# A change to a kernel

A Trainium2 kernel in raw Bass. Each change is traced through the code before it is run; then its result is given, and at the end why.

## The inputs

From the reference program:

~~~python
kernel_name = 'mk_conv_attn_hybrid_d2_conv_nchw96_8a6215'
~~~

The reference program's inputs, by name, type and shape:

~~~text
x: float32 [16, 96, 64, 64]
L0_conv_in_proj_w: float32 [384, 96]
L0_conv_conv2d_w: float32 [192, 1, 3, 3]
L0_conv_m_in_proj_w: float32 [384, 192]
L0_conv_m_conv1d_w: float32 [192, 1, 3]
L0_conv_m_conv1d_b: float32 [192]
L0_conv_m_x_proj_w: float32 [44, 192]
L0_conv_m_dt_proj_w: float32 [192, 12]
L0_conv_m_dt_proj_b: float32 [192]
L0_conv_m_A_log: float32 [192, 16]
L0_conv_m_D: float32 [192]
L0_conv_m_out_proj_w: float32 [192, 192]
L0_conv_out_proj_w: float32 [96, 192]
L1_attn_w1: float32 [192, 96]
L1_attn_bn1_gamma: float32 [192]
L1_attn_bn1_beta: float32 [192]
L1_attn_bn1_mean: float32 [192]
L1_attn_bn1_var: float32 [192]
L1_attn_r: float32 [192, 192]
L1_attn_i: float32 [192, 192]
L1_attn_rb: float32 [192]
L1_attn_ib: float32 [192]
L1_attn_w2: float32 [96, 192]
L1_attn_bn2_gamma: float32 [96]
L1_attn_bn2_beta: float32 [96]
L1_attn_bn2_mean: float32 [96]
L1_attn_bn2_var: float32 [96]
L1_ffn_W1: float32 [384, 96]
L1_ffn_b1: float32 [384]
L1_ffn_W2: float32 [96, 384]
L1_ffn_b2: float32 [96]
~~~

## The kernel

This version passes the check below. Parts that the changes do not touch are left out, as marked.

~~~python
import concourse.bass as bass
from concourse import mybir
from contextlib import ExitStack
F32 = mybir.dt.float32
BF16 = mybir.dt.bfloat16
F16 = mybir.dt.float16
F8 = mybir.dt.float8e5
ALU = mybir.AluOpType
ACT = mybir.ActivationFunctionType
B, C, H, W = 16, 96, 64, 64
L = H * W
DI = 2 * C
NS = 16
G = B // 2
TC = 512
NCH = L // TC
RUNS = G * NCH
HALO = (TC // W + 2) * (W + 2)
# ... lines 19 to 22 left out
class Steps:
    def __init__(self, sem, names):
        self.sem, self.names = sem, names.split()
    def after(self, run, name):
        return run * len(self.names) + (self.names.index(name) + 1)
def wait(eng, sem, value):
    if isinstance(value, int) and value <= 0:
        return
    eng.wait_ge(sem, value)
def stand_apart(eng, passed):
    eng.sem_inc(passed, 1)
def wait_step(eng, steps, run, name):
    wait(eng, steps.sem, steps.after(run, name))
def group_norm_stage(nc, x, group_mean, xn):
    CB = 512
    with ExitStack() as ctx:
        def sb(name, shape, dt=F32):
            return ctx.enter_context(nc.sbuf_tensor(name, shape, dt))
# ... lines 41 to 55 left out
        passed = ctx.enter_context(nc.semaphore("gn_passed"))
# ... lines 57 to 61 left out
        V = Steps(ctx.enter_context(nc.semaphore("gn_dve")), "stats mv gm dev vv rs norm")
# ... lines 63 to 66 left out
        def _(sp):
            sp.dma_start(gmat[:, :], group_mean).then_inc(s_const, 16)
            with sp.Fori(0, G) as g:
# ... lines 70 to 78 left out
        def _(dve):
            dve.wait_ge(s_zero, 2)
            with dve.Fori(0, G) as g:
                for b in range(2):
# ... lines 83 to 88 left out
                    stand_apart(dve, passed)
# ... lines 90 to 93 left out
                    nc.vector.tensor_tensor(dev[:, b, :], mv[:, b, 0:1], gm[:, b, :], ALU.subtract).then_inc(V.sem, 1)
                    wait_step(dve, V, r, "dev")
                    nc.vector.scalar_tensor_tensor(vv[:, b, :], dev[:, b, :], dev[:, b, :], mv[:, b, 1:2],
                                                   ALU.mult, ALU.add).then_inc(V.sem, 1)
# ... lines 98 to 101 left out
                    nc.vector.tensor_scalar(padded[:, b, 1:H + 1, 1:W + 1],
                                            xg[:, b, :].rearrange("c (h w) -> c h w", h=H),
                                            gm[:, b, :], rs[:, b, :], ALU.subtract, ALU.mult).then_inc(V.sem, 1)
        @block.tensor
        def _(pe):
            pe.wait_ge(s_const, 16)
            with pe.Fori(0, G) as g:
# ... lines 109 to 115 left out
        def _(act):
            act.wait_ge(s_zero, 2)
            with act.Fori(0, G) as g:
# ... lines 119 to 129 left out
def scan_stage(nc, xn, w, delta):
    with ExitStack() as ctx:
        def sb(name, shape, dt=F32):
            return ctx.enter_context(nc.sbuf_tensor(name, shape, dt))
        def sem(name):
            return ctx.enter_context(nc.semaphore(name))
# ... lines 136 to 138 left out
        wm = sb("wm", [128, 2, 6, 128])
        wmo = sb("wmo", [128, 6, 128])
        wout = sb("wout", [128, 3, C])
        xpw = sb("xpw", [128, 3, C])
        dtw = sb("dtw", [C, 3, 128])
# ... lines 144 to 147 left out
        keep = sb("keep", [128, RUNS])
        xin = sb("xin", [C, 2, 2, HALO])
        dt_ = sb("dt", [128, 2, 3, TC])
        dtx = sb("dtx", [128, 2, 3, TC])
        xs = sb("xs", [128, 2, 3, TC])
        zs = sb("zs", [128, 2, 3, TC])
        gs = sb("gs", [128, 2, 3, TC])
        bc = sb("bc", [C, 2, 2, TC], BF16)
        keepcol = sb("keepcol", [128, 2, 1])
        xa = sb("xa", [128, 3, TC])
        xh = sb("xh", [128, 3, TC + 2])
        ab = sb("ab", [128, 3, TC])
        lg = sb("lg", [128, 3, TC])
        xp = sb("xp", [C, TC])
        parts = sb("parts", [64, 3, TC], BF16)
        rest = sb("rest", [64, TC])
# ... lines 164 to 170 left out
        ot = sb("ot", [C, 2, TC])
        ps_b = ctx.enter_context(nc.psum_tensor("ps_b", [128, 2, TC], F32))
        ps_c = ctx.enter_context(nc.psum_tensor("ps_c", [128, 2, TC], F32))
        ps_y = ctx.enter_context(nc.psum_tensor("ps_y", [128, 2, TC], F32))
        ps_pp = ctx.enter_context(nc.psum_tensor("ps_pp", [128, 2, TC], F32))
        bank_a, bank_b = ps_pp[:, 0, :], ps_pp[:, 1, :]
        s_w = sem("weights_in")
        s_set = sem("setup_done")
        passed = sem("passed")
        with nc.Block() as block:
            @block.sync
            def _(sp):
                todo = [(win, "win"), (wgate, "wgate"), (wm, "wm"), (wmo, "wmo"), (wout, "wout"), (xpw, "xpw"),
                        (dtw, "dtw"), (cols, "cols"), (a_neg, "a_log"), (sel, "sel"), (ident, "ident"), (keep, "keep")]
                for tile, name in todo:
                    dims = " ".join("abcd"[:len(tile.shape) - 1])
                    flat = tile[:] if len(tile.shape) == 2 else tile[:].rearrange(f"p {dims} -> p ({dims})")
                    sp.dma_start(flat, w[name]).then_inc(s_w, 16)
                for k in range(3):
                    sp.dma_start(taps[:, :, k, :], w["conv"][k:k + 1].to_broadcast([C, 9, 128])).then_inc(s_w, 16)
                sp.wait_ge(s_w, 15 * 16)
            @block.vector
            def _(dve):
                dve.wait_ge(s_w, 15 * 16)
                for t in range(9):
                    nc.vector.tensor_tensor(taps[:, t, :, :], taps[:, t, :, :], win[:, :, :], ALU.mult)
                nc.vector.memset(hst[:, :], 0.0)
                nc.vector.memset(xh[:, :, :], 0.0)
            @block.scalar
            def _(act):
                act.wait_ge(s_w, 15 * 16)
                av = a_neg[:, :, :]
                nc.scalar.activation(av, av, ACT.Exp).then_inc(s_set, 1)
                act.wait_ge(s_set, 1)
                nc.scalar.mul(av, av, -1.0).then_inc(s_set, 1)
        xin_in = sem("xin_in")
        bc_in = sem("bc_in")
        stored = sem("stored")
        b_ready = sem("b_ready")
        c_ready = sem("c_ready")
        y_summed = sem("y_summed")
        da_ready = sem("da_ready")
        c_copied = sem("c_copied")
        u_ready = sem("u_ready")
        h_ready = sem("h_ready")
        hst_kept = sem("hst_kept")
        y_out = sem("y_out")
        p_ready = sem("p_ready")
# ... lines 219 to 274 stand in the diff
                    tap = n % 9
# ... lines 276 to 287 stand in the diff
                        return mm(out, weights[:, 1 + tile, :], src[:, 2, :], False, True)
                    mm(out, weights[:, 3, :], src[:, 0, :], True, False)
                    mm(out, weights[:, 4, :], src[:, 1, :], False, False)
                    return mm(out, weights[:, 5, :], src[:, 2, :], False, True)
                def gate(out, par, tile):
                    win_ = xin[:, par, :, :].rearrange("c b (h w) -> c b h w", w=W + 2)
                    if tile < 2:
# ... lines 295 to 301 stand in the diff
                        if S:
                            tile, n = s // 8, 2 * (s % 8)
                            if s == 0:
                                pe.wait_ge(bc_in, r * 96 + 96)
                            wait(pe, u_ready, U)
                            for j in range(2):
                                ins = mm(ps_b[:, j, :], sel[:, tile, n + j, :], bc[:, par, 0, :], True, True)
                            ins.then_inc(b_ready, 1)
                            wait(pe, c_copied, U)
                            for j in range(2):
                                ins = mm(ps_c[:, j, :], sel[:, tile, n + j, :], bc[:, par, 1, :], True, True)
                            ins.then_inc(c_ready, 1)
                        if (S and s >= 2) or (post and s < 2):
                            late = s < 2
                            rr, pv, sv = (r - 1, 1 - par, s + UN - 2) if late else (r, par, s - 2)
                            tile, first, last = sv // 8, sv % 8 == 0, sv % 8 == 7
                            if first:
                                wait(pe, y_out, rr * 3 + (tile - 1))
                            wait(pe, ps_ready, U - 1)
# ... lines 321 to 408 stand in the diff
                        if S:
                            tile, n = s // 8, 2 * (s % 8)
                            if n == 0:
                                wait_step(act, PO, r, f"d{tile}")
                            wait(act, h_ready, U - 1)
                            for j in range(2):
                                ins = nc.scalar.activation(da[:, s % 2, j, :], dt_[:, par, tile, :], ACT.Exp,
                                                           scale=a_neg[:, tile, n + j:n + j + 1])
                            ins.then_inc(da_ready, 1)
                            wait(act, c_ready, U + 1)
# ... lines 419 to 479 stand in the diff
                def keep_states(U, sv, pv):
# ... lines 481 to 487 stand in the diff
                        if pre and s == 0:
                            nc.vector.tensor_copy(keepcol[:, nx, :], keep_v[:, t, k, :]).then_inc(DV.sem, 1)
                            wait_step(dve, DV, i1, "keep")
                            wait_step(dve, DV, i1 - 1, "c2")
                            nc.vector.tensor_scalar(xh[:, :, 0:2], xh[:, :, TC:TC + 2], keepcol[:, nx, :], None, ALU.mult)\
                              .then_inc(DV.sem, 1)
# ... lines 494 to 500 stand in the diff
                            wait(dve, da_ready, U + 1)
                            wait(dve, p_ready, U - 1)
                            wait(dve, u_ready, U + 1)
                            wait(dve, hst_kept, U - (UN - 1))
                            for j in range(2):
                                ins = nc.vector.tensor_tensor_scan(
                                    h[:, s % 2, j, :], da[:, s % 2, j, :], u[:, s % 2, j, :],
                                    hst[:, 2 * s + j:2 * s + j + 1], ALU.mult, ALU.add)
                            ins.then_inc(h_ready, 1)
                            if s >= 1 and pre:
                                keep_states(U - 1, s - 1, par)
                        if s == 0 and S and not (isinstance(r, int) and r == 0):
                            keep_states(U - 1, UN - 1, 1 - par)
                        for tile, at, mine in ((0, 10, S), (1, 18, S), (2, 2, post)):
                            if s == at and mine:
                                rr, pv = (r, par) if tile < 2 else (r - 1, 1 - par)
                                wait(dve, y_summed, rr * UN + 8 * (tile + 1))
# ... lines 518 to 531 stand in the diff
                                nc.vector.tensor_scalar(o, xh[:, n, 2:TC + 2], cols[:, n, 2:3], None, ALU.mult)\
                                  .then_inc(DV.sem, 1)
                                wait_step(dve, DV, i1, f"a{n}")
                                nc.vector.scalar_tensor_tensor(o, xh[:, n, 1:TC + 1], cols[:, n, 1:2], o,
                                                               ALU.mult, ALU.add).then_inc(DV.sem, 1)
# ... lines 537 to 552 stand in the diff
            @block.gpsimd
# ... lines 554 to 560 stand in the diff
                        if S:
                            wait(pool, h_ready, U + 1)
                            wait(pool, c_copied, U + 1)
                            wait(pool, ps_ready, U)
                            tt(p[:, :, :], h[:, s % 2, :, :], cc[:, s % 2, :, :], ALU.mult).then_inc(p_ready, 1)
                            wait(pool, p_ready, U + 1)
                            wait(pool, y_summed, U - 1)
                            tt(ps[:, s % 2, :], p[:, 0, :], p[:, 1, :], ALU.add).then_inc(ps_ready, 1)
                        for tile, at, mine in ((0, 10, S), (1, 18, S), (2, 2, post)):
                            if s == at and mine:
                                rr, pv = (r, par) if tile < 2 else (r - 1, 1 - par)
                                wait(pool, y_out, rr * 3 + (tile + 1))
                                wait_step(pool, AC, rr, f"zs{tile}")
# ... lines 574 to 598 stand in the diff
                                tt(a, ab[:, n, :], a, ALU.subtract).then_inc(PO.sem, 1)
                                wait_step(pool, PO, i1, f"e{n}")
# ... lines 601 to 608 stand in the diff
        sp.dma_start(tile, src).then_inc(sem, 16)
    return 16 * len(pairs)
def spectrum_in_stage(nc, x, delta, w, spec):
    with ExitStack() as ctx:
        def sb(name, shape, dt=F32):
            return ctx.enter_context(nc.sbuf_tensor(name, shape, dt))
        def sem(name):
            return ctx.enter_context(nc.semaphore(name))
        def pb(name, shape):
            return ctx.enter_context(nc.psum_tensor(name, shape, F32))
        xt = sb("b1_xt", [C, 2, L])
        dl = sb("b1_dl", [C, 2, NCH, TC])
        tn = sb("b1_tn", [C, L])
        tp = sb("b1_tp", [C + 1, NF, NF])
        lv = sb("b1_lv", [C, L])
        sq = sb("b1_sq", [C, 2, TC])
        h0 = sb("b1_h0", [128, NF // 2, DI])
        fa = sb("b1_fa", [128, NF // 2, DI])
        cen = sb("b1_cen", [C, C])
        avg = sb("b1_avg", [C, C])
# ... lines 629 to 638 left out
        stored = sem("b1_stored")
# ... lines 640 to 647 left out
        def _(sp):
# ... lines 649 to 651 left out
            with sp.Fori(0, G) as g:
# ... lines 653 to 659 left out
                for b in range(2):
                    r = g * 2 + b
                    sp.wait_ge(fcopied, r * 12 + 12)
                    for par in range(2):
                        for ri in range(2):
                            p0 = 64 * par + 32 * ri
                            sp.dma_start(spec[g, ri, :, par::2, b, :], fa[p0:p0 + 32, :, :]).then_inc(stored, 16)
            sp.wait_ge(stored, B * 64)
        @block.gpsimd
        def _(pool):
# ... lines 670 to 672 left out
            with pool.Fori(0, G) as g:
# ... lines 674 to 678 left out
        def _(dve):
# ... lines 680 to 682 left out
            nc.vector.tensor_tensor(bn[:, 0, :], bn[:, 0, :], bn[:, 3, :], ALU.mult).then_inc(s_set, 1)
            dve.wait_ge(s_set, 5)
            nc.vector.tensor_tensor(w1[0:C, :], w1[0:C, :], bn[0:C, 0, :], ALU.mult).then_inc(s_set, 1)
            nc.vector.tensor_tensor(bn[:, 2, :], bn[:, 2, :], bn[:, 0, :], ALU.mult).then_inc(s_set, 1)
            dve.wait_ge(s_set, 7)
            nc.vector.tensor_tensor(w1[C:C + 1, :], bn[C:C + 1, 1, :], bn[C:C + 1, 2, :], ALU.subtract).then_inc(s_set, 1)
            with dve.Fori(0, G) as g:
                for b in range(2):
# ... lines 691 to 697 left out
                    nc.vector.tensor_tensor(tp[0:C, :, :].rearrange("p b a -> p a b"),
                                            tn[:, :].rearrange("p (a b) -> p a b", a=NF),
                                            lv[:, :].rearrange("p (a b) -> p a b", a=NF), ALU.mult).then_inc(normed, 1)
                    dve.wait_ge(stored, r * 64)
# ... lines 702 to 706 left out
        def _(act):
# ... lines 708 to 710 left out
            with act.Fori(0, G) as g:
# ... lines 712 to 735 left out
        def _(pe):
            pe.wait_ge(s_w, 5 * 16)
            pe.wait_ge(s_set, 8)
            with pe.Fori(0, G) as g:
                for b in range(2):
# ... lines 741 to 762 left out
                    for j in range(16):
# ... lines 764 to 767 left out
                        for a in range(2):
                            n2 = 2 * (2 * j + a)
                            ins = nc.tensor.matmul(ps_h[:, j % 2, a * DI:(a + 1) * DI], tp[:, n2:n2 + 2, :], w1[:, :],
                                                   start=True, stop=True)
                        ins.then_inc(hid, 1)
# ... lines 773 to 781 left out
def spectrum_mix_stage(nc, spec, w, back):
# ... lines 783 to 785 left out
    with ExitStack() as ctx:
        def sb(name, shape, dt=F32):
            return ctx.enter_context(nc.sbuf_tensor(name, shape, dt))
        def sem(name):
            return ctx.enter_context(nc.semaphore(name))
        at = sb("b2_at", [128, 4, K8, N2])
        dt_ = sb("b2_dt", [128, 4, K8, N2])
# ... lines 793 to 800 left out
        Z = sb("b2_z", [128, 2, N2])
        ps_r = ctx.enter_context(nc.psum_tensor("b2_ps_r", [128, 2, TC], F32))
        ps_i = ctx.enter_context(nc.psum_tensor("b2_ps_i", [128, 2, TC], F32))
        ps_d = ctx.enter_context(nc.psum_tensor("b2_ps_d", [128, 2, TC], F32))
        s_w = sem("b2_w_in")
        loaded = [sem(f"b2_loaded{q}") for q in range(4)]
        stored = [sem(f"b2_stored{q}") for q in range(4)]
# ... lines 808 to 849 left out
        def _(pe):
            pe.wait_ge(s_w, 144)
            with pe.Fori(0, G) as g:
                for i in range(NE + 2):
# ... lines 854 to 862 left out
                    if i >= 2:
# ... lines 864 to 870 left out
                        ins = nc.tensor.matmul(ps_d[:, bank, 0:N2], inv[:, e, :], Z[:, e % 2, :],
# ... lines 872 to 877 left out
        def _(dve):
            dve.wait_ge(s_w, 144)
            c1, c2 = (coef[:, j, :, :].rearrange("p b c -> p (b c)") for j in range(2))
# ... lines 881 to 918 left out
def output_stage(nc, x, delta, back, w, out):
    JG = 8
    with ExitStack() as ctx:
        def sb(name, shape, dt=F32):
            return ctx.enter_context(nc.sbuf_tensor(name, shape, dt))
        def sem(name):
            return ctx.enter_context(nc.semaphore(name))
        def pb(name, shape):
            return ctx.enter_context(nc.psum_tensor(name, shape, F32))
# ... lines 928 to 965 left out
        dl_in, stored = sem("b3_dl_in"), sem("b3_stored")
        passed = sem("b3_passed")
# ... lines 968 to 1118 left out
        def _(pe):
            pe.wait_ge(s_w, 160)
            pe.wait_ge(s_setv, 7)
            def mm(out_, lhsT, rhs, start=True, stop=True):
                return nc.tensor.matmul(out_, lhsT, rhs, start=start, stop=stop)
            with pe.Fori(0, G) as g:
                for b in range(2):
                    r = g * 2 + b
                    pe.wait_ge(dd_in[b], g * 64 + 64)
                    for j in range(JG + 1):
                        if j < JG:
                            pe.wait_ge(y0, r * JG + j)
                            pe.wait_ge(y1, r * JG + j)
                            for hf in range(2):
                                for a in range(4):
                                    ins = mm(ps_y[:, hf, a * 128:(a + 1) * 128],
# ... lines 1135 to 1152 left out
                    for k in range(NCH + 1):
# ... lines 1154 to 1161 left out
                        if k < NCH:
# ... lines 1163 to 1165 left out
                            for m in range(3):
                                ins = mm(ps_g[:, :], wq2[:, m, :], h8[:, m, :], m == 0, m == 2)
# ... lines 1168 to 1178 left out
def _constants(np, bf16):
# ... lines 1180 to 1185 left out
    keep = np.ones((128, RUNS))
# ... lines 1187 to 1227 left out
def _layouts(np, a):
# ... lines 1229 to 1231 left out
    def mix(m):
        t = m.T
        o = np.zeros((128, 6, 128), f)
        o[:, 0] = t[:128, :128]
        o[:64, 1] = t[128:, :128]
        o[64:, 2] = t[128:, :128]
        o[:, 3, :64] = t[:128, 128:]
        o[:, 4, 64:] = t[:128, 128:]
        o[:64, 5, :64] = t[128:, 128:]
        o[64:, 5, 64:] = t[128:, 128:]
        return o
# ... lines 1243 to 1264 left out
    xp = np.zeros((128, 3, C), f)
    for b in range(2):
        for dst, src, n in ((16 * b, 12, 16), (32 + 16 * b, 28, 16), (64 + 16 * b, 0, 12)):
# ... lines 1268 to 1310 left out
~~~

## The check

Each version is built for the chip and then run in the instruction-level simulator with its race detector on. The run must end, and the outputs must be finite and agree with the reference within bounds. A version can fail by a data race, a semaphore race, a deadlock, NaN or inf, wrong values, a read of memory that it has not written, or a refusal by the build. The simulator fills memory that was never written with NaN and refuses most reads of bytes that still belong to an earlier tile.

## Change 1, to the kernel above

~~~diff
--- before.py
+++ after.py
@@ -203,7 +203,7 @@
                 nc.scalar.activation(av, av, ACT.Exp).then_inc(s_set, 1)
                 act.wait_ge(s_set, 1)
                 nc.scalar.mul(av, av, -1.0).then_inc(s_set, 1)
-        xin_in = sem("xin_in")
+        xin_in = [sem("xin_in_even"), sem("xin_in_odd")]
         bc_in = sem("bc_in")
         stored = sem("stored")
         b_ready = sem("b_ready")
@@ -219,56 +219,59 @@
         ps_ready = sem("ps_ready")
         yz_ready = sem("yz_ready")
         T = range(3)
-        PE = Steps(sem("pe_pre"), "cv0 cv1 cv2 xm0 xm1 xm2 xp dt0 dt1 dt2 z0 z1 z2 g0 g1 g2")
-        AC = Steps(sem("act_pre"), "xa0 xa1 xa2 xm0 xm1 xm2 xs0 xs1 xs2 ab0 re0 ab1 re1 ab2 re2 "
-                                   "ex0 ex1 ex2 ln0 ln1 ln2 zs0 zs1 zs2 gs0 gs1 gs2")
-        DV = Steps(sem("dve_pre"), "keep hist a0 b0 c0 a1 b1 c1 a2 b2 c2 xp m0 m1 m2")
-        PO = Steps(sem("pool_pre"), "hi r1 mid r2 lo e0 l0 d0 x0 e1 l1 d1 x1 e2 l2 d2 x2")
+        PE = Steps(sem("pe_pre"), "xm0 xm1 xm2 xp dt0 dt1 dt2 z0 z1 z2 g0 g1 g2")
+        AC = Steps(sem("act_pre"), "xm0 xm1 xm2 xs0 xs1 xs2 hi ab0 re0 ab1 re1 ab2 re2 "
+                                   "ex0 ex1 ex2 mid zs0 zs1 zs2 gs0 gs1 gs2 ln0 ln1 ln2 lo")
+        PC = Steps(sem("pe_conv"), "cv0 cv1 cv2")
+        AX = Steps(sem("act_conv"), "xa0 xa1 xa2")
+        DV = Steps(sem("dve_pre"), "keep hist a0 b0 c0 a1 b1 c1 a2 b2 c2 xp m0 m1 m2 x0 x1 x2")
+        PO = Steps(sem("pool_pre"), "r1 r2 e0 l0 d0 e1 l1 d1 e2 l2 d2")
         PEQ = Steps(sem("pe_post"), "mo0 mo1 mo2 op0 op1")
         DVQ = Steps(sem("dve_post"), "yg0 yg1 yg2")
         ACQ = Steps(sem("act_post"), "ot0 ot1")
-        def flags(run_first, S, pre, post):
-            return S, pre, post
         def all_runs(eng, body):
-            body(-1, 1, 0, 0, False, True, False)
-            body(0, 0, 0, 1, True, True, False)
-            with eng.Fori(0, (RUNS - 2) // 2) as t:
+            body(-2, 0, 0, 0, True, False, False, False)
+            body(-1, 1, 0, 1, True, True, False, False)
+            body(0, 0, 1, 0, True, True, True, False)
+            with eng.Fori(0, (RUNS - 4) // 2) as t:
                 for k in range(2):
-                    body(t * 2 + (k + 1), (k + 1) % 2, t + 1, k, True, True, True)
-            body(RUNS - 1, 1, 0, 0, True, False, True)
-            body(RUNS, 0, 0, 0, False, False, True)
+                    body(t * 2 + (k + 1), (k + 1) % 2, t + (3 + k) // 2, (3 + k) % 2, True, True, True, True)
+            body(RUNS - 3, 1, RUNS // 2 - 1, 1, True, True, True, True)
+            body(RUNS - 2, 0, 0, 0, False, True, True, True)
+            body(RUNS - 1, 1, 0, 0, False, False, True, True)
+            body(RUNS, 0, 0, 0, False, False, False, True)
         xin_v = xn.rearrange("(t k) b c n -> t k c b n", k=2)
         delta_v = delta.rearrange("(t k) b c n -> t k c b n", k=2)
         with nc.Block() as block:
             @block.sync
             def _(sp):
-                def body(r, par, t, k, S, pre, post):
+                def body(r, par, t, k, conv, pre, S, post):
                     i1, q = r + 1, r - 1
+                    if conv:
+                        wait_step(sp, PE, r, "g2")
+                        sp.dma_start(xin[:, par, :, :], xin_v[t, k]).then_inc(xin_in[k], 16)
                     if pre:
-                        nx = 1 - par
-                        wait_step(sp, PE, i1 - 2, "g2")
-                        sp.dma_start(xin[:, nx, :, :], xin_v[t, k]).then_inc(xin_in, 16)
-                        wait_step(sp, PO, i1, "lo")
+                        wait_step(sp, AC, i1, "lo")
                         stand_apart(sp, passed)
                         wait(sp, c_ready, UN * (i1 - 1))
                         for m in range(3):
                             for j in range(2):
-                                sp.dma_start(bc[32 * m:32 * m + 32, nx, j, :],
+                                sp.dma_start(bc[32 * m:32 * m + 32, 1 - par, j, :],
                                              parts[32 * j:32 * j + 32, m, :]).then_inc(bc_in, 16)
                     if post:
                         wait_step(sp, ACQ, q, "ot1")
-                        tq, kq = out_index(q, t, k)
-                        sp.dma_start(delta_v[tq, kq], ot[:, :, :]).then_inc(stored, 16)
-                def out_index(q, t, k):
-                    if isinstance(q, int):
-                        return q // 2, q % 2
-                    return t - 1, k
+                        if isinstance(q, int):
+                            sp.dma_start(delta_v[q // 2, q % 2], ot[:, :, :]).then_inc(stored, 16)
+                        else:
+                            sp.dma_start(delta_v[t - 2 + (k + 1) // 2, 1 - k], ot[:, :, :]).then_inc(stored, 16)
+                sp.sem_inc(stored, 16)
                 all_runs(sp, body)
-                sp.wait_ge(stored, RUNS * 16)
+                sp.wait_ge(stored, RUNS * 16 + 16)
             @block.tensor
             def _(pe):
                 def mm(out, lhsT, rhs, start, stop):
                     return nc.tensor.matmul(out, lhsT, rhs, start=start, stop=stop)
+                CONV_AT = [0, 0, 3, 6, 9, 12, 15, 18, 22, 26, 30, 33, 36]
                 def conv_product(par, n):
                     tile = min(n // 9, 2)
                     b = n // 9 if tile < 2 else (n - 18) // 9
@@ -276,12 +279,12 @@
                     dy, dx = tap // 3, tap % 3
                     win_ = xin[:, par, b, :].rearrange("c (h w) -> c h w", w=W + 2)
                     group = tile if tile == 0 else (0 if tile == 1 else 1 + b)
-                    out = (bank_a, bank_b, bank_a)[tile]
+                    out = (bank_b, bank_a, bank_b)[tile]
                     first = n in (0, 9, 18)
                     last = n in (8, 17, 35)
                     ins = mm(out, taps[:, tap, group, :], win_[:, dy:dy + ROWS, dx:dx + W], first, last)
                     if last:
-                        ins.then_inc(PE.sem, 1)
+                        ins.then_inc(PC.sem, 1)
                 def mix(out, weights, src, tile):
                     if tile < 2:
                         mm(out, weights[:, 0, :], src[:, tile, :], True, False)
@@ -295,7 +298,7 @@
                         return mm(out, wgate[:, 0, :], win_[:, tile, 1:1 + ROWS, 1:1 + W], True, True)
                     mm(out, wgate[:, 1, :], win_[:, 0, 1:1 + ROWS, 1:1 + W], True, False)
                     return mm(out, wgate[:, 2, :], win_[:, 1, 1:1 + ROWS, 1:1 + W], False, True)
-                def body(r, par, t, k, S, pre, post):
+                def body(r, par, t, k, conv, pre, S, post):
                     i1, q, nx = r + 1, r - 1, 1 - par
                     for s in range(UN):
                         U = r * UN + s
@@ -321,88 +324,88 @@
                             mm(ps_y[:, (3 * pv + tile) % 2, :], ident[:, :], ps[:, sv % 2, :], first, last)\
                                 .then_inc(y_summed, 1)
                         if pre:
-                            if s < 9:
-                                if s == 0:
-                                    pe.wait_ge(xin_in, i1 * 16 + 16)
-                                    wait_step(pe, AC, i1 - 1, "gs1")
-                                for n in range(4 * s, 4 * s + 4):
-                                    if n == 9:
-                                        wait_step(pe, AC, i1 - 1, "gs2")
-                                    if n == 18:
-                                        wait_step(pe, AC, i1, "xa0")
-                                    conv_product(nx, n)
-                            if s == 10:
-                                wait_step(pe, AC, i1, "xa2")
+                            if s == 1:
+                                wait_step(pe, AX, i1, "xa2")
                                 mix(bank_a, wm[:, 0], xa, 0).then_inc(PE.sem, 1)
-                            if s == 11:
+                                mix(bank_b, wm[:, 0], xa, 1).then_inc(PE.sem, 1)
+                            if s == 2:
                                 wait_step(pe, AC, i1, "xm0")
-                                mix(bank_a, wm[:, 0], xa, 1).then_inc(PE.sem, 1)
-                                if post:
-                                    wait_step(pe, DVQ, q, "yg1")
-                                mix(bank_b, wm[:, 0], xa, 2).then_inc(PE.sem, 1)
-                            if s == 15:
-                                wait_step(pe, AC, i1, "xs2")
-                                for n in T:
-                                    ins = mm(bank_b[0:C, :], xpw[:, n, :], xs[:, nx, n, :], n == 0, n == 2)
-                                ins.then_inc(PE.sem, 1)
-                            if s == 17:
-                                wait_step(pe, DV, i1, "xp")
-                                mm(bank_b, dtw[:, 0, :], xp[:, :], True, True).then_inc(PE.sem, 1)
-                                if post:
-                                    wait_step(pe, ACQ, q, "ot1")
-                                mm(bank_a, dtw[:, 1, :], xp[:, :], True, True).then_inc(PE.sem, 1)
-                            if s == 18:
-                                wait_step(pe, AC, i1, "re0")
-                                mm(bank_b, dtw[:, 2, :], xp[:, :], True, True).then_inc(PE.sem, 1)
-                            if s == 19:
-                                wait_step(pe, AC, i1, "re1")
-                                mix(bank_a, wm[:, 1], xa, 0).then_inc(PE.sem, 1)
-                            if s == 20:
-                                wait_step(pe, AC, i1, "re2")
-                                mix(bank_b, wm[:, 1], xa, 1).then_inc(PE.sem, 1)
-                            if s == 21:
-                                wait_step(pe, AC, i1, "zs0")
-                                mix(bank_a, wm[:, 1], xa, 2).then_inc(PE.sem, 1)
-                            if s == 22:
-                                wait_step(pe, AC, i1, "zs1")
-                                gate(bank_b, nx, 0).then_inc(PE.sem, 1)
-                                wait_step(pe, AC, i1, "zs2")
-                                gate(bank_a, nx, 1).then_inc(PE.sem, 1)
-                            if s == 23:
-                                wait_step(pe, AC, i1, "gs0")
-                                gate(bank_b, nx, 2).then_inc(PE.sem, 1)
+                                mix(bank_a, wm[:, 0], xa, 2).then_inc(PE.sem, 1)
                         if post:
-                            if s == 9:
+                            if s == 4:
                                 pe.wait_ge(yz_ready, r * 3)
-                                if pre:
-                                    wait_step(pe, AC, i1, "xa1")
-                                else:
-                                    wait_step(pe, AC, RUNS - 1, "gs2")
-                                mix(bank_b, wmo, zs[:, nx], 0).then_inc(PEQ.sem, 1)
-                            if s == 10:
-                                wait_step(pe, DVQ, q, "yg0")
-                                mix(bank_b, wmo, zs[:, nx], 1).then_inc(PEQ.sem, 1)
-                            if s == 12:
                                 if pre:
                                     wait_step(pe, AC, i1, "xm1")
                                 else:
+                                    wait_step(pe, AC, RUNS - 1, "gs2")
                                     wait_step(pe, ACQ, q - 1, "ot1")
-                                mix(bank_a, wmo, zs[:, nx], 2).then_inc(PEQ.sem, 1)
-                            if s in (14, 15):
-                                n = s - 14
+                                mix(bank_b, wmo, zs[:, nx], 0).then_inc(PEQ.sem, 1)
+                                if pre:
+                                    wait_step(pe, AC, i1, "xm2")
+                                mix(bank_a, wmo, zs[:, nx], 1).then_inc(PEQ.sem, 1)
+                            if s == 5:
+                                wait_step(pe, DVQ, q, "yg0")
+                                mix(bank_b, wmo, zs[:, nx], 2).then_inc(PEQ.sem, 1)
+                        if pre and s == 6:
+                            if post:
+                                wait_step(pe, DVQ, q, "yg1")
+                            wait_step(pe, AC, i1, "xs2")
+                            for n in T:
+                                ins = mm(bank_a[0:C, :], xpw[:, n, :], xs[:, nx, n, :], n == 0, n == 2)
+                            ins.then_inc(PE.sem, 1)
+                        if post and s in (7, 8):
+                            n = s - 7
+                            if n == 0:
+                                wait_step(pe, DVQ, q, "yg2")
+                            else:
+                                wait_step(pe, ACQ, q, "ot0")
+                            mm(bank_b[0:C, :], wout[:, 0, :], gs[:, nx, n, :], True, False)
+                            mm(bank_b[0:C, :], wout[:, 1 + n, :], gs[:, nx, 2, :], False, True)\
+                                .then_inc(PEQ.sem, 1)
+                        if pre:
+                            if s == 8:
+                                wait_step(pe, DV, i1, "xp")
+                                mm(bank_a, dtw[:, 0, :], xp[:, :], True, True).then_inc(PE.sem, 1)
+                            if s == 9:
+                                if post:
+                                    wait_step(pe, ACQ, q, "ot1")
+                                mm(bank_b, dtw[:, 1, :], xp[:, :], True, True).then_inc(PE.sem, 1)
+                                wait_step(pe, AC, i1, "re0")
+                                mm(bank_a, dtw[:, 2, :], xp[:, :], True, True).then_inc(PE.sem, 1)
+                            if s == 10:
+                                wait_step(pe, AC, i1, "re1")
+                                mix(bank_b, wm[:, 1], xa, 0).then_inc(PE.sem, 1)
+                                wait_step(pe, AC, i1, "re2")
+                                mix(bank_a, wm[:, 1], xa, 1).then_inc(PE.sem, 1)
+                            if s == 11:
+                                wait_step(pe, AC, i1, "zs0")
+                                mix(bank_b, wm[:, 1], xa, 2).then_inc(PE.sem, 1)
+                                wait_step(pe, AC, i1, "zs1")
+                                gate(bank_a, nx, 0).then_inc(PE.sem, 1)
+                            if s == 12:
+                                wait_step(pe, AC, i1, "zs2")
+                                gate(bank_b, nx, 1).then_inc(PE.sem, 1)
+                                wait_step(pe, AC, i1, "gs0")
+                                gate(bank_a, nx, 2).then_inc(PE.sem, 1)
+                        if conv and s >= 12:
+                            if s == 12:
+                                pe.wait_ge(xin_in[k], t * 16 + 16)
+                            for n in range(CONV_AT[s - 12], CONV_AT[s - 11]):
                                 if n == 0:
-                                    wait_step(pe, DVQ, q, "yg2")
-                                else:
-                                    wait_step(pe, ACQ, q, "ot0")
-                                mm(bank_a[0:C, :], wout[:, 0, :], gs[:, nx, n, :], True, False)
-                                mm(bank_a[0:C, :], wout[:, 1 + n, :], gs[:, nx, 2, :], False, True)\
-                                    .then_inc(PEQ.sem, 1)
+                                    wait_step(pe, AC, i1, "gs1")
+                                if n == 9:
+                                    wait_step(pe, AC, i1, "gs2")
+                                if n == 18:
+                                    wait_step(pe, AX, r + 2, "xa0")
+                                conv_product(par, n)
                 all_runs(pe, body)
             @block.scalar
             def _(act):
+                ZG_AT = {11: (0, 1), 12: (2, 3, 4), 13: (5,)}
+                XA_AT = (16, 19, 23)
                 def silu(out, in_, bias=0.0):
                     return nc.scalar.activation(out, in_, ACT.Silu, bias=bias)
-                def body(r, par, t, k, S, pre, post):
+                def body(r, par, t, k, conv, pre, S, post):
                     i1, q, nx = r + 1, r - 1, 1 - par
                     for s in range(UN):
                         U = r * UN + s
@@ -419,61 +422,65 @@
                             wait(act, p_ready, U - 1)
                             nc.scalar.activation(cc[:, s % 2, :, :], ps_c[:, :, :], ACT.Copy).then_inc(c_copied, 1)
                         if pre:
-                            if s in (3, 5):
-                                n = 0 if s == 3 else 1
-                                wait_step(act, PE, i1, f"cv{n}")
-                                wait_step(act, PE, i1 - 1, "z2")
-                                silu(xa[:, n, :], (bank_a, bank_b)[n]).then_inc(AC.sem, 1)
-                            if s == 9:
-                                wait_step(act, PE, i1, "cv2")
-                                silu(xa[:, 2, :], bank_a).then_inc(AC.sem, 1)
-                            if s in (10, 11):
-                                if s == 10:
+                            if s in (2, 3):
+                                if s == 2:
                                     wait_step(act, DV, i1, "hist")
-                                for n in ((0,), (1, 2))[s - 10]:
+                                for n in ((0, 1), (2,))[s - 2]:
                                     wait_step(act, PE, i1, f"xm{n}")
-                                    nc.scalar.activation(xh[:, n, 2:TC + 2], (bank_a, bank_a, bank_b)[n], ACT.Copy)\
+                                    nc.scalar.activation(xh[:, n, 2:TC + 2], (bank_a, bank_b, bank_a)[n], ACT.Copy)\
                                       .then_inc(AC.sem, 1)
-                            if s == 14:
+                            if s == 5:
                                 for n in T:
                                     wait_step(act, DV, i1, f"c{n}")
                                     silu(xs[:, nx, n, :], xs[:, nx, n, :], cols[:, n, 3:4]).then_inc(AC.sem, 1)
-                            if s in (18, 19):
-                                if s == 18:
+                            if s == 8:
+                                wait_step(act, DV, i1, "xp")
+                                wait(act, bc_in, 96 * i1)
+                                nc.scalar.activation(parts[:, 0, :], xp[0:64, :], ACT.Copy).then_inc(AC.sem, 1)
+                            if s in (9, 10):
+                                if s == 9:
                                     wait_step(act, PO, i1 - 1, "d2")
                                     wait(act, da_ready, UN * (i1 - 1))
-                                for n in ((0,), (1, 2))[s - 18]:
+                                for n in ((0,), (1, 2))[s - 9]:
                                     wait_step(act, PE, i1, f"dt{n}")
-                                    src = (bank_b, bank_a, bank_b)[n]
+                                    src = (bank_a, bank_b, bank_a)[n]
                                     nc.scalar.activation(ab[:, n, :], src, ACT.Abs, bias=cols[:, n, 5:6])\
                                       .then_inc(AC.sem, 1)
                                     nc.scalar.activation(dt_[:, nx, n, :], src, ACT.Relu, bias=cols[:, n, 5:6])\
                                       .then_inc(AC.sem, 1)
-                            if s == 20:
+                            if s == 10:
                                 for n in T:
                                     wait_step(act, AC, i1, f"ab{n}")
                                     nc.scalar.activation(ab[:, n, :], ab[:, n, :], ACT.Exp, scale=-1.0)\
                                       .then_inc(AC.sem, 1)
+                                wait_step(act, PO, i1, "r1")
+                                nc.scalar.activation(parts[:, 1, :], rest[:, :], ACT.Copy).then_inc(AC.sem, 1)
+                            if s == 14:
                                 for n in T:
                                     wait_step(act, AC, i1, f"ex{n}")
                                     nc.scalar.activation(lg[:, n, :], ab[:, n, :], ACT.Ln, bias=1.0)\
                                       .then_inc(AC.sem, 1)
-                            if s in (21, 22):
-                                if s == 21:
-                                    wait_step(act, PEQ, q, "mo2")
-                                for n in ((0, 1), (2,))[s - 21]:
-                                    wait_step(act, PE, i1, f"z{n}")
-                                    silu(zs[:, nx, n, :], (bank_a, bank_b, bank_a)[n]).then_inc(AC.sem, 1)
-                            if s == 23:
-                                wait_step(act, PEQ, q, "op1")
-                                for n in T:
-                                    wait_step(act, PE, i1, f"g{n}")
-                                    silu(gs[:, nx, n, :], (bank_b, bank_a, bank_b)[n]).then_inc(AC.sem, 1)
-                        if post and s in (15, 16):
-                            n = s - 15
+                                wait_step(act, PO, i1, "r2")
+                                nc.scalar.activation(parts[:, 2, :], rest[:, :], ACT.Copy).then_inc(AC.sem, 1)
+                            if s in ZG_AT:
+                                for n in ZG_AT[s]:
+                                    if n == 0:
+                                        wait_step(act, PEQ, q, "mo2")
+                                    if n == 3:
+                                        wait_step(act, PEQ, q, "op1")
+                                    wait_step(act, PE, i1, f"z{n}" if n < 3 else f"g{n - 3}")
+                                    silu((zs, gs)[n // 3][:, nx, n % 3, :], (bank_b, bank_a)[n % 2]).then_inc(AC.sem, 1)
+                        if conv:
+                            for n in T:
+                                if s == XA_AT[n]:
+                                    wait_step(act, PC, r + 2, f"cv{n}")
+                                    wait_step(act, PE, i1, "z2")
+                                    silu(xa[:, n, :], (bank_b, bank_a, bank_b)[n]).then_inc(AX.sem, 1)
+                        if post and s in (8, 9):
+                            n = s - 8
                             wait_step(act, PEQ, q, f"op{n}")
-                            wait(act, stored, q * 16)
-                            nc.scalar.activation(ot[:, n, :], bank_a[0:C, :], ACT.Copy).then_inc(ACQ.sem, 1)
+                            wait(act, stored, q * 16 + 16)
+                            nc.scalar.activation(ot[:, n, :], bank_b[0:C, :], ACT.Copy).then_inc(ACQ.sem, 1)
                 all_runs(act, body)
             @block.vector
             def _(dve):
@@ -481,12 +488,13 @@
                     wait(dve, h_ready, U + 1)
                     nc.vector.tensor_scalar(hst[:, 2 * sv:2 * sv + 2], h[:, sv % 2, :, TC - 1], keepcol[:, 1 - pv, :],
                                             None, ALU.mult).then_inc(hst_kept, 1)
-                def body(r, par, t, k, S, pre, post):
+                def body(r, par, t, k, conv, pre, S, post):
                     i1, q, nx = r + 1, r - 1, 1 - par
                     for s in range(UN):
                         U = r * UN + s
                         if pre and s == 0:
-                            nc.vector.tensor_copy(keepcol[:, nx, :], keep_v[:, t, k, :]).then_inc(DV.sem, 1)
+                            at = keep_v[:, i1 // 2, i1 % 2, :] if isinstance(i1, int) else keep_v[:, t - 1 + k, 1 - k, :]
+                            nc.vector.tensor_copy(keepcol[:, nx, :], at).then_inc(DV.sem, 1)
                             wait_step(dve, DV, i1, "keep")
                             wait_step(dve, DV, i1 - 1, "c2")
                             nc.vector.tensor_scalar(xh[:, :, 0:2], xh[:, :, TC:TC + 2], keepcol[:, nx, :], None, ALU.mult)\
@@ -494,7 +502,7 @@
                         if S:
                             tile = s // 8
                             if s % 8 == 0:
-                                wait_step(dve, PO, r, f"x{tile}")
+                                wait_step(dve, DV, r, f"x{tile}")
                             wait(dve, b_ready, U + 1)
                             dtx_b = dtx[:, par, tile:tile + 1, :].to_broadcast([128, 2, TC])
                             nc.vector.tensor_tensor(u[:, s % 2, :, :], ps_b[:, :, :], dtx_b, ALU.mult).then_inc(u_ready, 1)
@@ -518,14 +526,13 @@
                                 nc.vector.scalar_tensor_tensor(
                                     xs[:, pv, tile, :], xs[:, pv, tile, :], cols[:, tile, 4:5],
                                     ps_y[:, (3 * pv + tile) % 2, :], ALU.mult, ALU.add).then_inc(y_out, 1)
-                        if post and s in (10, 11, 12):
-                            n = s - 10
+                        if post and s in (4, 5, 6):
+                            n = s - 4
                             wait_step(dve, PEQ, q, f"mo{n}")
-                            nc.vector.tensor_tensor(gs[:, nx, n, :], (bank_b, bank_b, bank_a)[n], gs[:, nx, n, :],
+                            nc.vector.tensor_tensor(gs[:, nx, n, :], (bank_b, bank_a, bank_b)[n], gs[:, nx, n, :],
                                                     ALU.mult).then_inc(DVQ.sem, 1)
                         if pre:
-                            if s in (11, 12, 13):
-                                n = s - 11
+                            for n in {3: (0, 1), 4: (2,)}.get(s, ()):
                                 wait_step(dve, AC, i1, f"xm{n}")
                                 wait(dve, y_out, 3 * r)
                                 o = xs[:, nx, n, :]
@@ -537,16 +544,22 @@
                                 wait_step(dve, DV, i1, f"b{n}")
                                 nc.vector.scalar_tensor_tensor(o, xh[:, n, 0:TC], cols[:, n, 0:1], o,
                                                                ALU.mult, ALU.add).then_inc(DV.sem, 1)
-                            if s == 16:
+                            if s == 7:
                                 wait_step(dve, PE, i1, "xp")
                                 wait_step(dve, PE, i1 - 1, "dt2")
-                                wait_step(dve, PO, i1 - 1, "lo")
-                                nc.vector.tensor_copy(xp[:, :], bank_b[0:C, :]).then_inc(DV.sem, 1)
-                            if s == 21:
+                                wait_step(dve, PO, i1 - 1, "r1")
+                                wait_step(dve, AC, i1 - 1, "hi")
+                                nc.vector.tensor_copy(xp[:, :], bank_a[0:C, :]).then_inc(DV.sem, 1)
+                            if s == 12:
                                 wait(dve, u_ready, UN * (i1 - 1))
                                 for n in T:
                                     wait_step(dve, AC, i1, f"ex{n}")
                                     nc.vector.tensor_scalar(dtx[:, nx, n, :], ab[:, n, :], 1.0, 1.0, ALU.add, ALU.subtract)\
+                                      .then_inc(DV.sem, 1)
+                            if s == 21:
+                                for n in T:
+                                    wait_step(dve, PO, i1, f"d{n}")
+                                    nc.vector.tensor_tensor(dtx[:, nx, n, :], dt_[:, nx, n, :], xs[:, nx, n, :], ALU.mult)\
                                       .then_inc(DV.sem, 1)
                 keep_v = keep[:, :].rearrange("p (t k o) -> p t k o", k=2, o=1)
                 all_runs(dve, body)
@@ -554,7 +567,7 @@
             def _(pool):
                 def tt(out, a, b, op):
                     return nc.gpsimd.tensor_tensor(out, a, b, op)
-                def body(r, par, t, k, S, pre, post):
+                def body(r, par, t, k, conv, pre, S, post):
                     i1, q, nx = r + 1, r - 1, 1 - par
                     for s in range(UN):
                         U = r * UN + s
@@ -574,25 +587,13 @@
                                 tt(zs[:, pv, tile, :], xs[:, pv, tile, :], zs[:, pv, tile, :], ALU.mult)\
                                     .then_inc(yz_ready, 1)
                         if pre:
-                            if s == 17:
-                                wait_step(pool, DV, i1, "xp")
-                                wait(pool, bc_in, 96 * i1)
-                                stand_apart(pool, passed)
-                                nc.gpsimd.tensor_copy(parts[:, 0, :], xp[0:64, :]).then_inc(PO.sem, 1)
-                                wait_step(pool, PO, i1, "hi")
-                                tt(rest[:, :], xp[0:64, :], parts[:, 0, :], ALU.subtract).then_inc(PO.sem, 1)
-                            if s == 18:
-                                wait_step(pool, PO, i1, "r1")
-                                stand_apart(pool, passed)
-                                nc.gpsimd.tensor_copy(parts[:, 1, :], rest[:, :]).then_inc(PO.sem, 1)
-                                wait_step(pool, PO, i1, "mid")
-                                tt(rest[:, :], rest[:, :], parts[:, 1, :], ALU.subtract).then_inc(PO.sem, 1)
-                            if s == 19:
-                                wait_step(pool, PO, i1, "r2")
-                                stand_apart(pool, passed)
-                                nc.gpsimd.tensor_copy(parts[:, 2, :], rest[:, :]).then_inc(PO.sem, 1)
-                            if s in (21, 22, 23):
-                                n = s - 21
+                            if s in (9, 12):
+                                first = s == 9
+                                wait_step(pool, AC, i1, "hi" if first else "mid")
+                                tt(rest[:, :], (xp[0:64, :], rest[:, :])[s // 12], parts[:, s // 12, :], ALU.subtract)\
+                                    .then_inc(PO.sem, 1)
+                            if s in (15, 17, 19):
+                                n = (s - 15) // 2
                                 wait_step(pool, DV, i1, f"m{n}")
                                 wait_step(pool, AC, i1, f"ln{n}")
                                 a, b, d = dtx[:, nx, n, :], lg[:, n, :], dt_[:, nx, n, :]
@@ -601,8 +602,6 @@
                                 tt(b, b, a, ALU.add).then_inc(PO.sem, 1)
                                 wait_step(pool, PO, i1, f"l{n}")
                                 tt(d, d, b, ALU.add).then_inc(PO.sem, 1)
-                                wait_step(pool, PO, i1, f"d{n}")
-                                tt(a, d, xs[:, nx, n, :], ALU.mult).then_inc(PO.sem, 1)
                 all_runs(pool, body)
 def load_consts(sp, sem, pairs):
     for tile, src in pairs:
~~~

### Trace

1. Hunks in order.
 - `xin_in` becomes two semaphores.
 - Step lists: PE, AC, DV and PO are changed; PC (`cv`) and AX (`xa`) are new.
 - `all_runs` gains run -2 and a `conv` flag two runs ahead.
 - SP: loads xin in parity `par`, waits AC `lo`, has new delta indices, and gives `stored` a bias of 16.
 - PE: convolution moves to s>=12; banks a and b are swapped; post work moves to s=4..8.
 - ACT: takes over hi/mid/lo; the gates go to s=11..13 and `xa` to 16, 19, 23.
 - DVE: new `keep_v` index, earlier s, and the x products at s=21.
 - Pool: keeps r1, r2, e, l, d.

2. Run indices. RUNS = 64, UN = 24. Static runs are -2, -1, 0; the loop has 30 trips for runs 1..60; then 61..64.
 - Run r convolves input r+2. Run 1 (t=0,k=0) passes t=1,k=1: input 3. Run 2 passes t=2,k=0: input 4. Run 61 passes 31,1: input 63. That makes 64 inputs.
 - delta: run 1 stores q=0 at [1-2+1, 0] = [0,0]; run 2 stores q=1 at [2-2+0, 1] = [0,1].
 - keep: run 1 needs i1=2 and gets [1-1+1, 0] = [1,0]; run 2 needs 3 and gets [1,1]. All agree.

3. Do step lists match issue order?
 - PE: s=1 xm0 xm1, 2 xm2, 6 xp, 8 dt0, 9 dt1 dt2, 10 z0 z1, 11 z2 g0, 12 g1 g2.
 - ACT: s=2 xm0 xm1, 3 xm2, 5 xs0-2, 8 hi, 9 ab0 re0, 10 ab1 re1 ab2 re2 ex0-2 mid, 11 zs0 zs1, 12 zs2 gs0 gs1, 13 gs2, 14 ln0-2 lo.
 - DVE: keep hist, a0..c1 at 3, a2..c2 at 4, xp 7, m 12, x 21.
 - Pool: r1 9, r2 12, then e l d at 15, 17, 19.
 Each list equals its names string.

4. xin. SP in run r writes `xin[:, par]` after `wait_step(sp, PE, r, "g2")`; run 2 waits 2*13+13 = 39. Input r's gates are the last readers of that parity, issued in run r-1 at s=12, after its convolution; TensorE matmuls complete in order. PE waits `xin_in[k]` at `t*16+16`, input 4 being t=2: 48, the third load on the even semaphore. Loads two inputs apart are separated by g2, so one semaphore never has two in flight.

5. Banks. Could a matmul meet a reader?
 - Bank b: cv0 waits gs1; cv2 (n=18, s=19) waits xa0 from ACT s=16; xm1 waits xa2; mo0 waits xm1; mo2 waits yg0; op0 waits yg2; op1 waits ot0; dt1 waits ot1; z0 waits re1; z2 waits zs0; g1 waits zs2.
 - Bank a: cv1 (n=9) waits gs2; xm0 waits xa2, which follows xa1 on ACT; xm2 waits xm0; mo1 waits xm2; xp waits yg1 and xs2; dt0 waits DV xp; dt2 waits re0; z1 waits re2; g0 waits zs1; g2 waits gs0.
 - Without post (runs -1, 0), dt1 has no ot1 wait, but xm1 was read before xs2, which PE waited on. Run 63 waits AC 63 gs2; run 64 waits ACQ 62 ot1, behind yg2.
 Readers pick the same banks: xm (a,b,a), dt (a,b,a), xa (b,a,b), yg (b,a,b), z/g `n % 2`. No accumulation group shares a bank with another open one: conv tile 2 closes at n=35, before the next s=1.

6. Does the earlier issue order cycle?
 - s=4: mo0 needs `yz_ready >= 3r`; Pool gives tile 2 at s=2 from DVE's y_out at s=2, from PE's late sum at s=1.
 - s=5: mo2 needs yg0 (DVE s=4).
 - s=6: xp needs xs2 (ACT s=5), which needs c2 (DVE s=4).
 - s=7: op0 needs yg2 (DVE s=6).
 - s=8: op1 needs ot0; ACT's s=8 first needs DV xp (DVE s=7, PE s=6), then op0.
 - s=9: ACT does ab0 and re0 from dt0 (PE s=8), then ot1; PE's dt1 and dt2 follow.
 - s=10: re1, re2, then r1 from Pool s=9.
 - s=12: PE g1 waits zs2, g2 waits gs0; ACT issues gs1 after those.
 - s=21: DVE waits d2 from Pool s=19.
 Each points back to an earlier s, or within one s to work placed earlier. The loads come from SP's start of the same run; SP's previous run needs only lo (s=14) and ot1 (s=9). No cycle.

7. xs moved earlier: DVE's a0 and a1 at s=3 overwrite `xs[:, nx]` of input r-1, which Pool reads in `tt(zs[:, pv, tile, :], xs...`. `wait(dve, y_out, 3 * r)` says nothing about Pool's read for tile 2. For tile 2, a2 at s=4 comes after yg0, which waited mo0, behind `yz_ready >= 3r`. For tiles 0 and 1 Pool read in run r-1 at s=10 and 18; DVE's scan at s=3 has waited `p_ready >= U-1` = 24r+2, from Pool instructions after those. Each Q7 core works in order and an instruction completes only once all eight cores have, so the later count covers the reads. Ordered.

8. dtx and dt_. Pool no longer forms x. DVE waits PO `d{n}`, behind l, before overwriting `dtx`, and reads `dt_` complete and `xs`, whose silu precedes ln on ACT. The next run waits `DV, r, x{tile}` before u, a same-engine read closed by a semaphore. ACT rewrites that parity's `dt_` two runs later, having waited h_ready counts past those products.

9. parts, rest, xp. hi waits `bc_in >= 96*i1`: six loads of 16 per input, all earlier reads of `parts` done. r1 waits hi, mid waits r1, r2 waits mid, lo waits r2; `s // 12` gives 0 and 1. Next input's r1 waits its hi, behind the earlier lo. xp waits dt2, r1 and hi of the previous input, its three readers. ACT writes bf16 into SBUF, legal.

10. xa, zs, gs. `xa` is rewritten after z2 of input r+1. zs0 waits mo2; gs0 waits op1. keepcol, hst and xh keep their waits.

11. `sp.sem_inc(stored, 16)`: ACT waits `q*16+16`, 16 at q=0 and 32 at q=1; the last SP wait is 1040. Store q is issued only after ot1 of q, so no other increment can meet that wait. The Trainium skill's DMA page says a DMA semaphore must be 0 at first DMA use; here it holds 16, still a multiple of 16. The increment precedes the store in SP's stream, and the skill does not describe a refusal. The count stays right; a doubt remains.

12. Lines left out between the hunks hold scan and y code; the printed counts fit them. No fault was found. The riskiest new access is DVE's early write of `xs[:, nx, 0:2]`, closed by `wait(dve, p_ready, U - 1)`, and for tile 2 by `pe.wait_ge(yz_ready, r * 3)` through yg0. The forecast is a pass, with the biased `stored` and that indirect order as residual risk.

Verdict before the run: it passes the check (chance of passing: 80 in 100).

### Result

The version passed the check.

## Why change 1 passed

A near version failed with a semaphore race:

~~~text
SemaphoreRace: PE (I-530) waits for semaphore $114 xin_in >= 16, which can be met by SP (I-387) (incremented it to 16) and also by SP (I-388) (incremented it to 32): on hardware the wait may pass after either.
~~~

From that version to this one (the hunks that bear on the fault; 4 others are left out):

~~~diff
--- before.py
+++ after.py
@@ -204,5 +204,5 @@
                 act.wait_ge(s_set, 1)
                 nc.scalar.mul(av, av, -1.0).then_inc(s_set, 1)
-        xin_in = sem("xin_in")
+        xin_in = [sem("xin_in_even"), sem("xin_in_odd")]
         bc_in = sem("bc_in")
         stored = sem("stored")
@@ -250,5 +250,5 @@
                     if conv:
                         wait_step(sp, PE, r, "g2")
-                        sp.dma_start(xin[:, par, :, :], xin_v[t, k]).then_inc(xin_in, 16)
+                        sp.dma_start(xin[:, par, :, :], xin_v[t, k]).then_inc(xin_in[k], 16)
                     if pre:
                         wait_step(sp, AC, i1, "lo")
@@ -391,5 +390,5 @@
                         if conv and s >= 12:
                             if s == 12:
-                                pe.wait_ge(xin_in, (r + 2) * 16 + 16)
+                                pe.wait_ge(xin_in[k], t * 16 + 16)
                             for n in range(CONV_AT[s - 12], CONV_AT[s - 11]):
                                 if n == 0:
~~~

The place most open to failure is the load of `xin`, which now runs two inputs ahead. `wait_step(sp, PE, r, "g2")` asks for r*13+13. That is -13 at run -2 and 0 at run -1, and `wait` returns for values of 0 or less, so the first two loads are issued with nothing between them.

In the near version both incremented the single `xin_in`, and PE waited `(r + 2) * 16 + 16`, which is 16 at run -2. The message names this: I-387 brings the semaphore to 16, I-388 to 32, and either may meet the wait.

Here `.then_inc(xin_in[k], 16)` gives each parity its own semaphore, and PE waits `xin_in[k]` at `t * 16 + 16`. The next load on the same semaphore, input r+2, waits for g2 of input r. PE issues that g2 in run r-1, after its wait for input r's load in run r-2, so one increment alone can meet each wait.

The deciding rule, that a wait must not be meetable by different increments, comes from the message. The DMA page supports it: engine completions of two DMAs in flight can together fill one count, so it asks for one semaphore per in-flight slot. The near version on a chip: not run.

The trace in hindsight. Step 4 decided it: "one semaphore never has two in flight" rests on the two semaphores, which the near version lacked, and on the g2 wait, which both versions have. One detail there is false: "Input r's gates are the last readers of that parity, issued in run r-1 at s=12"; gate 0 is issued at s=11, while gates 1 and 2 are at s=12. The argument rests on g2 and stands.

"UN = 24" in step 2 has no printed definition; three tiles of eight steps support it. The scan and y lines that step 12 calls left out between the hunks are printed in the kernel above. Step 6's "needs only lo (s=14) and ot1 (s=9)" omits SP's waits for g2 and for `c_ready`; both are met by work of earlier runs, so its conclusion stands.

Step 11's doubt over `stored` starting at 16 is settled for the build and simulator only. The DMA page's rule of 0 at first DMA use remains against it on a chip, not run.

To carry over. When a prefetch is deepened so that two DMAs may be in flight before the first wait, check that each in-flight slot has its own semaphore and that the next load on it is ordered after the consumer's wait or after the increments which that wait counts, first runs with skipped waits included.
